# A change to a kernel

A Trainium2 kernel in raw Bass. Each change is traced through the code before it is run; then its result is given, and at the end why.

## The inputs

From the reference program:

~~~python
kernel_name = 'mk_adaln_d2_jaxref_r8_a4f2d6'
~~~

The reference program's inputs, by name, type and shape:

~~~text
L0_attn_q: float32 [8, 512, 128]
L0_attn_wq: float32 [128, 128]
L0_attn_wk: float32 [128, 128]
L0_attn_wv: float32 [128, 128]
L0_attn_wo: float32 [128, 128]
L0_ffn_uzman_embeddings: float32 [8, 128]
L0_ffn_W1: float32 [8, 128, 512]
L0_ffn_b1: float32 [8, 512]
L0_ffn_W2: float32 [8, 512, 128]
L0_ffn_b2: float32 [8, 128]
L0_ffn_onbellek_durumu: float32 [8]
L0_c: float32 [8, 128]
L0_wmod: float32 [128, 768]
L1_attn_W_qkv: float32 [384, 128]
L1_ffn_W1: float32 [8, 128, 512]
L1_ffn_b1: float32 [8, 512]
L1_ffn_W2: float32 [8, 512, 128]
L1_ffn_b2: float32 [8, 128]
L1_ffn_Wr: float32 [128, 8]
L1_ffn_br: float32 [8]
L1_c: float32 [8, 128]
L1_wmod: float32 [128, 768]
~~~

## The kernel

This version passes the check below. Parts that the changes do not touch are left out, as marked.

~~~python
from contextlib import ExitStack
import concourse.bass as bass
from concourse import mybir
P = 128
F32 = mybir.dt.float32
BF16 = mybir.dt.bfloat16
I32 = mybir.dt.int32
ALU = mybir.AluOpType
ACT = mybir.ActivationFunctionType
AX = mybir.AxisListType
NB = 8
S = 512
D = 128
J = S // P
E = 8
HID = 512
HC = HID // P
TOPK = [2, 1]
NR = [2 * E, E]
GROUPS = [(3, 5), (4, 4)]
FIRST = [(0, n) for n, _ in GROUPS]
GT = [[J * n for n in group] for group in GROUPS]
NC = [[TOPK[L] * n for n in GT[L]] for L in (0, 1)]
NT = [[c + E for c in NC[L]] for L in (0, 1)]
ALL = [sum(n) for n in NT]
MAX_GT, MAX_NC, MAX_NT = [max(max(a) for a in x) for x in (GT, NC, NT)]
LEAD = [3, 2]
BIAS = 4
ROUTE_AT = [(1, 0), (1, 1), (1, 2), (1, 3), (2, 0), (2, 1), (2, 3)]
SP, PE, Activation, DVE = (mybir.EngineType.SP, mybir.EngineType.PE, mybir.EngineType.Activation, mybir.EngineType.DVE)
LN_EPS = 1e-5
NORM_EPS = 1e-8
CACHE_BONUS = 0.1
BIG = 3.0e38
MAGIC = 0x5F3759DF
def adaln_kernel(nc, L0_attn_q, L0_attn_wq, L0_attn_wk, L0_attn_wv, L0_attn_wo,
                 L0_ffn_uzman_embeddings, L0_ffn_W1, L0_ffn_b1, L0_ffn_W2, L0_ffn_b2,
                 L0_ffn_onbellek_durumu, L0_c, L0_wmod, L1_attn_W_qkv, L1_ffn_W1, L1_ffn_b1,
                 L1_ffn_W2, L1_ffn_b2, L1_ffn_Wr, L1_ffn_br, L1_c, L1_wmod, out):
    W1_D, W2_D = [L0_ffn_W1, L1_ffn_W1], [L0_ffn_W2, L1_ffn_W2]
    B1_D, B2_D = [L0_ffn_b1, L1_ffn_b1], [L0_ffn_b2, L1_ffn_b2]
    C_D, WMOD_D = [L0_c, L1_c], [L0_wmod, L1_wmod]
    SCALE = [(D / 16) ** -0.5, D ** -0.5]
    xs_d = [nc.dram_tensor(f"xs_scratch{g}", (max(NT[0][g], NT[1][g]) * P, D), F32, kind="Internal").ap() for g in (0, 1)]
    ys_d = [[nc.dram_tensor(f"ys_scratch{L}{g}", (NT[L][g] * P, D), F32, kind="Internal").ap() for g in (0, 1)]
            for L in (0, 1)]
    mod_d = [nc.dram_tensor(f"mod_scratch{L}", (NB, 4 * D), F32, kind="Internal").ap() for L in (0, 1)]
    b2_d = nc.dram_tensor("b2_scratch", (E, D), F32, kind="Internal").ap()
    ctx = ExitStack()
    with ctx:
        def sb(name, shape, dt=F32):
            return ctx.enter_context(nc.sbuf_tensor(name, shape, dt))
        def sem(name):
            return ctx.enter_context(nc.semaphore(name))
        def sem2(name):
            return [sem(f"{name}_{L}") for L in (0, 1)]
        ps_a = ctx.enter_context(nc.psum_tensor("ps_a", [P, 512], F32))
        ps_b = ctx.enter_context(nc.psum_tensor("ps_b", [P, 512], F32))
        ps_s = ctx.enter_context(nc.psum_tensor("ps_s", [P, 2, 512], F32))
        ps_p = ctx.enter_context(nc.psum_tensor("ps_p", [P, 2, 512], F32))
        ps_o = ctx.enter_context(nc.psum_tensor("ps_o", [P, 2, 512], F32))
        X = sb("X", [P, NB * J, D])
        W1 = sb("W1", [P, 4, HID])
        W2 = [sb(f"W2_{L}", [P, E, HC, D]) for L in (0, 1)]
        B2 = [sb(f"B2_{L}", [P, E, D]) for L in (0, 1)]
        MB = sb("MB", [P, NB, 3, D])
        GBB = [sb(f"GBB_{L}", [P, NB, D]) for L in (0, 1)]
        H = sb("H", [P, NB * J, D])
        Hc = sb("Hc", [P, 2, J, D])
        xn = sb("xn", [P, 2, J, D])
        hT = sb("hT", [P, 2, S])
        gT = sb("gT", [P, 2, S])
        V = sb("V", [P, 2, J, D])
        prob = sb("prob", [P, 2, S])
        probT = sb("probT", [P, 2, J, P])
        hT2 = sb("hT2", [P, S])
        sq = sb("sq", [P, J, D])
        xt = sb("xt", [P, 4, D])
        xT = sb("xT", [P, 2, P])
        hTm = sb("hTm", [P, 2, HC, P])
        yt = sb("yt", [P, 4, D])
        yg = sb("yg", [P, 4, 2, D])
        On = yg[:, :, 0, :]
        acc = sb("acc", [P, 2, D])
        A = [sb(f"A_{L}", [P, D]) for L in (0, 1)]
        WvT = [sb(f"WvT_{L}", [P, D]) for L in (0, 1)]
        woT = sb("woT", [P, D])
        WG = sb("WG", [P, 2, D])
        RW = [sb(f"RW_{L}", [P, NR[L]]) for L in (0, 1)]
        caT = [sb(f"caT_{L}", [P, NB]) for L in (0, 1)]
        saT = [sb(f"saT_{L}", [P, NB]) for L in (0, 1)]
        ident = sb("ident", [P, P])
        upper = sb("upper", [P, P], BF16)
        ones = sb("ones", [P, P], BF16)
        rev8 = sb("rev8", [P, E])
        up8 = sb("up8", [P, E])
        thr16 = sb("thr16", [P, MAX_GT])
        iotaT = sb("iotaT", [P, MAX_NT])
        run = [[sb(f"run_{L}{g}", [P, E * NC[L][g]]) for g in (0, 1)] for L in (0, 1)]
        onesf = sb("onesf", [P, E])
        bonus = sb("bonus", [P, E])
        brB = sb("brB", [P, E])
        stats = sb("stats", [P, 2, 2, J, 6])
        mv = sb("mv", [P, 2, NB + 5, J, 2])
        var = sb("var", [P, 3, NB + 5, J])
        rdev = sb("rdev", [P, 3, NB + 5, J])
        newton = sb("newton", [P, 2, 3, J])
        nb1 = sb("nb1", [P, NB, J])
        negm = sb("negm", [P, 8])
        rowsum = sb("rowsum", [P, 8])
        rinv = sb("rinv", [P, 8])
        sims = sb("sims", [P, NB * J, NR[0]])
        score = sb("score", [P, MAX_GT, E])
        rtmp = sb("rtmp", [P, MAX_GT, E])
        cmpt = sb("cmpt", [P, MAX_NT, E])
        M = sb("M", [P, E * MAX_NC])
        Mb = sb("Mb", [P, E * MAX_NC], BF16)
        cum = sb("cum", [P, E * MAX_NC])
        tot = sb("tot", [P, E * MAX_NC])
        row = sb("row", [P, 8, MAX_GT])
        exs = sb("exs", [P, 3, E])
        slotf = sb("slotf", [P, MAX_NC])
        slot = sb("slot", [P, 2, MAX_NC], I32)
        weight = sb("weight", [P, 2, NB * J])
        eidf = sb("eidf", [P, MAX_NT])
        eid = sb("eid", [P, max(ALL)], I32)
        crow = sb("crow", [NB, 4, D])
        silu_c = sb("silu_c", [NB, 3, D])
        scT = sb("scT", [P, NB])
        gate = sb("gate", [NB, 2, D])
        wsm = [sb(f"wsm_{L}", [P, 4 - L, D]) for L in (0, 1)]
        erow = sb("erow", [E, 2, D])
        nte = sb("nte", [E, 8])
        wmod = [sb(f"wmod_{L}", [P, 6 * D]) for L in (0, 1)]
        b1row = sb("b1row", [E * HC, 2, D])
        b1T = [sb(f"b1T_{L}", [P, E * HC]) for L in (0, 1)]
        relu_b1 = sb("relu_b1", [P, E * HC])
        b2row = sb("b2row", [E, D])
        rcol = sb("rcol", [P, 4, E])
        rrow = sb("rrow", [E, D])
        in_small = sem2("in_small")
        in_c, in_w = sem2("in_c"), sem2("in_w")
        in_x = [sem(f"in_x_{b}") for b in range(NB)]
        in_moe = sem2("in_moe")
        consts = sem("consts")
        passed = sem("passed")
        s_act, s_pe, s_dve = sem("setup_act"), sem("setup_pe"), sem("setup_dve")
        rows_ready = sem("rows_ready")
        mod_out, mod_in = sem2("mod_out"), sem2("mod_in")
        b2_out, b2_in = sem("b2_out"), sem("b2_in")
        xs_zero = sem("xs_zero")
        chain = sem("dve_chain")
        pool_chain = sem("pool_chain")
        ln1_ready = sem2("ln1_ready")
        xn_ready = sem2("xn_ready")
        xn_chain = sem2("xn_chain")
        h_tr = sem2("h_tr")
        hT_ready = sem2("hT_ready")
        g_mm = sem2("g_mm")
        gT_ready = sem2("gT_ready")
        v_mm = sem2("v_mm")
        v_ready = sem2("v_ready")
        s_mm = sem2("s_mm")
        negm_ready = sem2("negm_ready")
        exp_done = sem2("exp_done")
        rinv_ready = sem2("rinv_ready")
        pt_mm = sem2("pt_mm")
        pt_ready = sem2("pt_ready")
        pv_mm = sem2("pv_mm")
        o_done = sem2("o_done")
        wg_ready = sem2("wg_ready")
        y_mm = sem("y_mm")
        y_add = sem("y_add")
        hc_ready = sem2("hc_ready")
        hkeep = [[sem(f"hkeep_{L}_{u}") for u in (0, 1)] for L in (0, 1)]
        p_tr = sem2("p_tr")
        hT2_ready = sem2("hT2_ready")
        r_mm = sem2("r_mm")
        r_ready = sem2("r_ready")
        sq_ready = sem("sq_ready")
        m_ready, rank_mm, rank_read, route_done = sem("m_ready"), sem("rank_mm"), sem("rank_read"), sem("route_done")
        gap_ready, gap_exp = sem("gap_ready"), sem("gap_exp")
        scat = [[sem(f"scat_{L}_{g}") for g in (0, 1)] for L in (0, 1)]
        ld = [[sem(f"ld_{L}_{h}") for h in (0, 1)] for L in (0, 1)]
        w1_in = [[sem(f"w1_in_{L}_{r}") for r in range(4)] for L in (0, 1)]
        st = [[sem(f"st_{L}_{h}") for h in (0, 1)] for L in (0, 1)]
        xt_mm = sem2("xt_mm")
        xT_ready = sem2("xT_ready")
        up_mm = sem2("up_mm")
        hTm_ready = sem2("hTm_ready")
        dn_mm = sem2("dn_mm")
        y_ready = sem2("y_ready")
        gat_end = [sem(f"gat_end_{c}") for c in range(GT[1][1])]
        gat = [[sem(f"gat_{L}_{r}") for r in range(4)] for L in (0, 1)]
        comb_chain = sem2("comb_chain")
        comb_done = sem2("comb_done")
        stored = sem("stored")
        paced = {
            "pe": h_tr + g_mm + v_mm + s_mm + pt_mm + pv_mm + [y_mm] + p_tr + r_mm + xt_mm + up_mm + dn_mm,
            "act": hT_ready + gT_ready + v_ready + [sq_ready] + exp_done + pt_ready + [o_done[0]] + hT2_ready + xT_ready + hTm_ready,
            "dve": ln1_ready + negm_ready + rinv_ready + [o_done[1], y_add] + hc_ready + r_ready
                   + y_ready + comb_done,
            "pool": xn_ready + wg_ready,
        }
        def upto(n):
            return min(n, NB)
        def wait_apart(eng, s, value):
            eng.wait_ge(s, value)
            if not isinstance(value, int):
                eng.sem_inc(passed, 1)
        def experts(engine, q):
            return nc.values_load_multi_w_load_instructions(
                eid[0:1, bass.ds(q * 4, 4)], engines=[engine], min_val=0, max_val=E - 1,
                skip_runtime_bounds_check_because="it counts experts up to E - 1")[1]
        def bias(eng, name):
            for s in paced[name]:
                eng.sem_inc(s, BIAS)
        block = ctx.enter_context(nc.Block())
        @block.sync
        def _(sp):
# ... lines 221 to 225 left out
            def load_batch(b):
                sp.dma_start(X[:, b * J:(b + 1) * J, :], L0_attn_q[b].rearrange("(p j) d -> p j d", j=J)).then_inc(in_x[b], 16)
            def load_mods(L):
                sp.dma_start(MB[:, :, :, :].rearrange("p b m d -> p b (m d)"),
                             mod_d[L][:, 0:3 * D].partition_broadcast(P)).then_inc(mod_in[L], 16)
                sp.dma_start(GBB[L][:, :, :], mod_d[L][:, 3 * D:4 * D].partition_broadcast(P)).then_inc(mod_in[L], 16)
# ... lines 232 to 265 left out
            def load(L, g, q, h, first=False):
                if not first:
                    sp.wait_ge(xt_mm[L], BIAS + q * 4 + (2 * h - 2))
                sp.dma_start(xt[:, 2 * h:2 * h + 2, :], rows(xs_d[g], q * 4 + (2 * h - g * NT[L][0]))).then_inc(ld[L][h], 16)
            def weights(L, e, q, r, first=False):
                if not first:
                    sp.wait_ge(up_mm[L], BIAS + q * 4 + (r - 3))
                sp.dma_start(W1[:, r, :], W1_D[L][bass.ds(e, 1), :, :].rearrange("a d h -> d (a h)")).then_inc(w1_in[L][r], 16)
            def store(L, g, q, h):
                sp.wait_ge(y_ready[L], BIAS + q * 4 + (2 * h + 2))
                sp.dma_start(rows(ys_d[L][g], q * 4 + (2 * h - g * NT[L][0])), yt[:, 2 * h:2 * h + 2, :]).then_inc(st[L][h], 16)
            def rows(scratch, t):
                return scratch[bass.ds(t * P, 2 * P), :].rearrange("(k p) d -> p k d", p=P)
            def fetch(L, g, q, g_a=0, g_b=0, stores=2, first=False):
                e = experts(SP, q)
                load(L, g, q, 0, first)
                weights(L, e[0], q, 0, first)
                weights(L, e[1], q, 1, first)
                if stores == 2:
                    store(L, g_a, q - 2, 1)
                load(L, g, q, 1, first)
                weights(L, e[2], q, 2, first)
                weights(L, e[3], q, 3, first)
                if stores:
                    store(L, g_b, q - 1, 0)
            def keep(L, q):
                sp.wait_ge(hc_ready[L], BIAS + q + 1)
                sp.dma_start(H[:, q * J:(q + 1) * J, :], Hc[:, q % 2, :, :]).then_inc(hkeep[L][q % 2], 16)
            sp.wait_ge(xs_zero, 32)
            for L in (0, 1):
                for q in range(NB):
                    keep(L, q)
                NG, NQ = NT[L][0] // 4, ALL[L] // 4
# ... lines 299 to 301 left out
                fetch(L, 0, 1, stores=1)
                with sp.Fori(2, NG, 1) as q:
                    fetch(L, 0, q)
                sp.wait_ge(route_done, 2 * L + 2)
                sp.wait_ge(scat[L][1], 16 * NC[L][1])
                fetch(L, 1, NG)
                fetch(L, 1, NG + 1, 0, 1)
                if L == 0:
                    sp.wait_ge(rows_ready, 3)
                    sp.dma_start(mod_d[1], crow[:, :, :].rearrange("b m d -> b (m d)")).then_inc(mod_out[1], 16)
                    sp.dma_start(b2_d, rrow[:, :]).then_inc(b2_out, 16)
                fetch(L, 1, NG + 2, 1, 1)
                if L == 0:
                    sp.wait_ge(mod_out[1], 16)
                    load_mods(1)
                    sp.wait_ge(b2_out, 16)
                    sp.dma_start(B2[1][:, :, :].rearrange("p e d -> p (e d)"),
                                 b2_d.rearrange("e d -> (e d)").partition_broadcast(P)).then_inc(b2_in, 16)
                with sp.Fori(NG + 3, NQ, 1) as q:
                    fetch(L, 1, q, 1, 1)
                store(L, 1, NQ - 2, 1)
# ... lines 323 to 330 left out
        def _(pe):
# ... lines 332 to 334 left out
            def setup_products(L):
                pe.wait_ge(consts, 3)
                pe.wait_ge(in_w[L], 16 * 4)
                mm(ps_p[:, 0, 0:D], wsm[L][:, 0, :], wsm[L][:, 1, :], start=True, stop=True)
                tr(ps_p[:, 1, 0:D], wsm[L][:, 2, :], ident[:, :])
                pe.wait_ge(s_dve, 5 * L + 1)
                tr(ps_p[:, 1, D:D + NB], silu_c[:, 2, :], ident[0:NB, 0:NB]).then_inc(s_pe, 1)
            def setup_mods(L):
                pe.wait_ge(s_dve, 5 * L + 2)
                mm(ps_p[:, 1, D + NB:D + 2 * NB], wmod[L][:, D:2 * D], scT[:, :], start=True, stop=True)
                mm(ps_p[:, 1, D + 2 * NB:D + 3 * NB], wmod[L][:, 0:D], scT[:, :], start=True, stop=True).then_inc(s_pe, 1)
                mm(rows_bank[L], scT[:, :], wmod[L][:, 2 * D:6 * D], start=True, stop=True).then_inc(s_pe, 1)
            def setup_rest(L):
                pe.wait_ge(in_small[L], 16 * 4)
                last = tr(ps_p[:, 1, 2 * D:2 * D + E * HC], b1row[:, L, :], ident[0:E * HC, 0:E * HC])
                if L == 0:
                    tr(ps_p[:, 1, 3 * D:4 * D], wsm[0][:, 3, :], ident[:, :])
                    pe.wait_ge(s_dve, 4)
                    k = 2 * D + E * HC
                    tr(ps_p[:, 1, k:k + E], erow[:, 0, :], ident[0:E, 0:E])
                    last = tr(ps_p[:, 1, k + E:k + 2 * E], erow[:, 1, :], ident[0:E, 0:E])
                last.then_inc(s_pe, 1)
            def constant_columns():
                pe.wait_ge(in_moe[1], 16)
                pe.wait_ge(s_dve, 10)
                for e in range(E):
                    for c in range(HC):
                        mm(ps_b[:, e:e + 1], W2[1][:, e, c, :], relu_b1[:, e * HC + c:e * HC + c + 1], start=(c == 0), stop=(c == HC - 1))
                tr(ps_b[:, E:2 * E], b2row[:, :], ident[0:E, 0:E]).then_inc(s_pe, 1)
            def constant_rows():
                pe.wait_ge(s_dve, 11)
                tr(ps_b[0:E, D:2 * D], rcol[:, 3, :], ident[:, :]).then_inc(s_pe, 1)
            def head_tr(L, b):
                pe.wait_ge(xn_ready[L], BIAS + b + 1)
                pe.wait_ge(v_ready[L], BIAS + b)
                for j in range(J):
                    last = tr(ps_a[:, j * P:(j + 1) * P], xn[:, b % 2, j, :], ident[:, :])
                last.then_inc(h_tr[L], 1)
            def head_g(L, b):
                pe.wait_ge(hT_ready[L], BIAS + b + 1)
                pe.wait_ge(r_ready[L], BIAS + b - 3)
                if L == 0:
                    pe.wait_ge(y_add, BIAS + b - 2)
                mm(ps_b[:, :], A[L][:, :], hT[:, b % 2, :], start=True, stop=True).then_inc(g_mm[L], 1)
            def head_v(L, b):
                pe.wait_ge(hT_ready[L], BIAS + b + 1)
                pe.wait_ge(hT2_ready[L], BIAS + b - 2)
                if L == 1:
                    pe.wait_ge(wg_ready[1], BIAS + b + 1)
                w = WvT[0][:, :] if L == 0 else WG[:, b % 2, :]
                for j in range(J):
                    last = mm(ps_a[:, j * P:(j + 1) * P], hT[:, b % 2, j * P:(j + 1) * P], w, start=True, stop=True)
                last.then_inc(v_mm[L], 1)
            def scores(L, n):
                b, j = n // J, n % J
                if j == 0:
                    pe.wait_ge(gT_ready[L], BIAS + b + 1)
                pe.wait_ge(exp_done[L], BIAS + n - 1)
                mm(ps_s[:, j % 2, :], gT[:, b % 2, j * P:(j + 1) * P], hT[:, b % 2, :], start=True, stop=True).then_inc(s_mm[L], 1)
            def prob_tr(L, n):
                pe.wait_ge(exp_done[L], BIAS + n + 1)
                pe.wait_ge(pt_ready[L], BIAS + n - 1)
                for c in range(J):
                    last = tr(ps_p[:, n % 2, c * P:(c + 1) * P], prob[:, n % 2, c * P:(c + 1) * P], ident[:, :])
                last.then_inc(pt_mm[L], 1)
            def prob_v(L, n):
                b = n // J
                pe.wait_ge(pt_ready[L], BIAS + n + 1)
                if n % J == 0:
                    pe.wait_ge(v_ready[L], BIAS + b + 1)
                pe.wait_ge(o_done[L], BIAS + n - 1)
                for c in range(J):
                    last = mm(ps_o[:, n % 2, 0:D], probT[:, n % 2, c, :], V[:, b % 2, c, :], start=(c == 0), stop=(c == J - 1))
                last.then_inc(pv_mm[L], 1)
            def out_proj(b):
                pe.wait_ge(o_done[0], BIAS + 4 * b + 4)
                pe.wait_ge(wg_ready[0], BIAS + b + 1)
                pe.wait_ge(r_ready[0], BIAS + b)
                pe.wait_ge(gT_ready[0], BIAS + upto(b + 3))
                for j in range(J):
                    last = mm(ps_b[:, j * P:(j + 1) * P], On[:, j, :], WG[:, b % 2, :], start=True, stop=True)
                last.then_inc(y_mm, 1)
            def post_tr(L, q):
                pe.wait_ge(hc_ready[L], BIAS + q + 1)
                pe.wait_ge(v_ready[L], BIAS + upto(q + 3))
                pe.wait_ge(hT_ready[L], BIAS + upto(q + 4))
                for j in range(J):
                    last = tr(ps_a[:, j * P:(j + 1) * P], Hc[:, q % 2, j, :], ident[:, :])
                last.then_inc(p_tr[L], 1)
            def router(L, q):
                pe.wait_ge(hT2_ready[L], BIAS + q + 1)
                pe.wait_ge(gT_ready[L], BIAS + upto(q + 4))
                if L == 0:
                    pe.wait_ge(y_add, BIAS + q + 1)
                w = NR[L]
                for j in range(J):
                    last = mm(ps_b[:, j * w:(j + 1) * w], hT2[:, j * P:(j + 1) * P], RW[L][:, :], start=True, stop=True)
                last.then_inc(r_mm[L], 1)
            def ranks(L, g):
                n = E * NC[L][g]
                pe.wait_ge(m_ready, 2 * L + g + 1)
                if g == 0:
                    pe.wait_ge(r_ready[L], BIAS + FIRST[L][1] + 1)
                    before, total = ps_b[:, 0:n], ps_b[:, n:2 * n]
                else:
                    before, total = ps_p[:, 0, 0:n], ps_p[:, 1, 0:n]
                mm(before, upper[:, :], Mb[:, 0:n], start=True, stop=True)
                mm(total, ones[:, :], Mb[:, 0:n], start=True, stop=True).then_inc(rank_mm, 1)
            def body(L, b):
                for j in range(J):
                    n = 4 * b + j
                    if j == 0 and b + 1 < NB:
                        head_g(L, b + 1)
                    if j == 1 and b == FIRST[L][1] + 2:
                        pe.wait_ge(rank_read, 2 * L + 1)
                    if j == 1 and b >= 1 and L == 0:
                        out_proj(b - 1)
                    prob_tr(L, n)
                    if j == 0 and b >= 2:
                        post_tr(L, b - 2)
                    if n + 2 < NB * J:
                        scores(L, n + 2)
                    if n >= 1:
                        prob_v(L, n - 1)
                    if j == 0:
                        if b >= 2:
                            router(L, b - 2)
                        if b == FIRST[L][1] + 2:
                            ranks(L, 0)
                    if j == 1 and b + 1 < NB:
                        head_v(L, b + 1)
                    if j == 2 and b + 2 < NB:
                        head_tr(L, b + 2)
            def x_tr(L, q, r):
                if r % 2 == 0:
                    pe.wait_ge(ld[L][r // 2], (q + 1) * 16)
                pe.wait_ge(xT_ready[L], BIAS + q * 4 + r)
                tr(ps_a[:, 0:P], xt[:, r, :], ident[:, :]).then_inc(xt_mm[L], 1)
            def up(L, q, r):
                pe.wait_ge(w1_in[L][r], (q + 1) * 16)
                pe.wait_ge(xT_ready[L], BIAS + q * 4 + (r + 1))
                pe.wait_ge(hTm_ready[L], BIAS + q * 4 + (r - 1))
                for c in range(HC):
                    last = mm(ps_s[:, r % 2, c * P:(c + 1) * P], W1[:, r, c * P:(c + 1) * P], xT[:, r % 2, :], start=True, stop=True)
                last.then_inc(up_mm[L], 1)
            def down(L, q, r, e):
                pe.wait_ge(hTm_ready[L], BIAS + q * 4 + (r + 1))
                pe.wait_ge(y_ready[L], BIAS + q * 4 + (r - 1))
                for c in range(HC):
                    last = mm(ps_o[:, r % 2, 0:D], hTm[:, r % 2, c, :],
                              W2[L][:, bass.ds(e, 1), c, :].rearrange("p a d -> p (a d)"), start=(c == 0), stop=(c == HC - 1))
                last.then_inc(dn_mm[L], 1)
            def quad(L, q, between=(), last=False):
                e = experts(PE, q)
                for r in range(4):
                    if not (last and r >= 2):
                        x_tr(L, q + (r + 2) // 4, (r + 2) % 4)
                    if not (last and r == 3):
                        up(L, q + (r + 1) // 4, (r + 1) % 4)
                    down(L, q, r, e[r])
                    if r < len(between):
                        between[r]()
                    if last and L == 0 and r == 2:
                        pe.wait_ge(xT_ready[0], BIAS + ALL[0])
                        head_tr(1, 0)
                    if last and L == 0 and r == 3:
                        head_g(1, 0)
            setup_products(0)
            setup_mods(0)
            for L in (0, 1):
                NG, NQ = NT[L][0] // 4, ALL[L] // 4
                if L == 0:
                    head_tr(0, 0)
                    head_g(0, 0)
                    setup_rest(0)
                head_v(L, 0)
                scores(L, 0)
                scores(L, 1)
                head_tr(L, 1)
                if L == 0:
                    pe.wait_ge(s_dve, 5)
                for b in range(NB):
                    body(L, b)
                prob_v(L, NB * J - 1)
                post_tr(L, NB - 2)
                router(L, NB - 2)
                if L == 0:
                    out_proj(NB - 1)
                pe.wait_ge(exp_done[L], BIAS + NB * J)
                pe.wait_ge(o_done[L], BIAS + NB * J)
                pe.wait_ge(hT2_ready[L], BIAS + NB - 1)
                pe.wait_ge(in_moe[L], 16 * in_moe_all[L])
                pe.wait_ge(route_done, 2 * L + 1)
                x_tr(L, 0, 0)
                x_tr(L, 0, 1)
                up(L, 0, 0)
                quad(L, 0)
                pe.wait_ge(xT_ready[L], BIAS + 6)
                post_tr(L, NB - 1)
                pe.wait_ge(hT2_ready[L], BIAS + NB)
                quad(L, 1, [lambda: router(L, NB - 1)])
                ranks(L, 1)
                quad(L, 2)
                if L == 0:
                    pe.wait_ge(rank_read, 2)
                    for q, part in enumerate((lambda: setup_products(1), lambda: setup_mods(1), lambda: setup_rest(1),
                                              constant_columns, constant_rows)):
                        quad(0, 3 + q)
                        part()
                if L == 1:
                    with pe.Fori(3, NG, 1) as q:
                        quad(L, q)
                pe.wait_ge(route_done, 2 * L + 2)
                with pe.Fori(NG, NQ - 1, 1) as q:
                    quad(L, q)
                quad(L, NQ - 1, last=True)
                if L == 0:
                    pe.wait_ge(y_ready[0], BIAS + ALL[0])
        @block.gpsimd
        def _(pool):
            bias(pool, "pool")
            g = nc.gpsimd
            steps = [0]
            def link(ins):
                steps[0] += 1
                ins.then_inc(pool_chain, 1)
                pool.wait_ge(pool_chain, steps[0])
            g.memset(H[:, 0:J, :], 0.0).then_inc(consts, 1)
            link(g.memset(ident[:, :], 0.0))
            link(g.affine_select(out=ident[:, :], in_=ident[:, :], compare_op=ALU.not_equal, fill=1.0, base=0,
                                 pattern=[[-1, P]], channel_multiplier=1))
            link(g.memset(ones[:, :], 1.0))
            link(g.affine_select(out=upper[:, :], in_=ones[:, :], compare_op=ALU.is_gt, fill=0.0, base=0,
                                 pattern=[[1, P]], channel_multiplier=-1))
            kw = dict(channel_multiplier=0, allow_small_or_imprecise_dtypes=True)
            link(g.iota(rev8[:, :], pattern=[[-1, E]], base=E, **kw))
            link(g.iota(up8[:, :], pattern=[[1, E]], base=1, **kw))
            link(g.iota(thr16[:, :], pattern=[[P, MAX_GT]], base=0, **kw))
            link(g.iota(iotaT[:, :], pattern=[[1, MAX_NT]], base=0, **kw))
            link(g.memset(onesf[:, :], 1.0))
            for L in (0, 1):
                for k in (0, 1):
                    link(g.memset(run[L][k][:, :], 1.0))
                    last = g.memset(run[L][k][:, :].rearrange("p (e c) -> p e c", e=E)[:, :, 0:1], 0.0)
                last.then_inc(consts, 1)
            def normalise(L, b):
                u = b % 2
                pool.wait_ge(ln1_ready[L], BIAS + b + 1)
                pool.wait_ge(h_tr[L], BIAS + b - 1)
                def wide(stat):
                    return stat.unsqueeze(2).to_broadcast([P, J, D])
                g.tensor_tensor(xn[:, u, :, :], X[:, b * J:(b + 1) * J, :], wide(rdev[:, 1, b + 3 - LEAD[L], :]), ALU.mult).then_inc(xn_chain[L], 1)
                pool.wait_ge(xn_chain[L], b + 1)
                g.tensor_tensor(xn[:, u, :, :], xn[:, u, :, :], wide(nb1[:, b, :]), ALU.add).then_inc(xn_ready[L], 1)
            def scale_weights(L, b):
                pool.wait_ge([y_mm, v_mm[1]][L], BIAS + b - 1)
                g.tensor_tensor(WG[:, b % 2, :], [woT, WvT[1]][L][:, :], MB[:, b, 0, :], ALU.mult).then_inc(wg_ready[L], 1)
            def scatter(L, grp):
                pool.wait_ge(route_done, 2 * L + grp + 1)
                for u in (0, 1):
                    pool.wait_ge(hkeep[L][u], 16 + 16 * ((FIRST[L][grp] + GROUPS[L][grp] + 1 - u) // 2))
                if L == 0 and grp == 0:
                    pool.wait_ge(xs_zero, 32)
                for c in range(NC[L][grp]):
                    g.indirect_dma_start(out=xs_d[grp], out_offset=bass.IndirectOffsetOnAxis(ap=slot[:, grp, c:c + 1], axis=0),
                                         in_=H[:, FIRST[L][grp] * J + c % GT[L][grp], :], in_offset=None).then_inc(scat[L][grp], 16)
            def gather(L, grp, i):
                count = FIRST[L][grp] * J + i
                pool.wait_ge(comb_done[L], BIAS + count - 3)
                for k in range(TOPK[L]):
                    c = i + k * GT[L][grp]
                    g.indirect_dma_start(out=yg[:, i % 4, k, :], out_offset=None, in_=ys_d[L][grp],
                                         in_offset=bass.IndirectOffsetOnAxis(ap=slot[:, grp, c:c + 1], axis=0)).then_inc(gat[L][i % 4], 16)
            def stored_rows(L, grp):
                for h in (0, 1):
                    pool.wait_ge(st[L][h], 16 + 16 * (sum(NT[L][0:grp + 1]) // 4))
            pool.wait_ge(in_x[0], 16)
            normalise(0, 0)
            normalise(0, 1)
            for L in (0, 1):
                if L == 1:
                    normalise(1, 0)
                    normalise(1, 1)
                    pool.wait_ge(mod_in[1], 32)
                    scale_weights(1, 0)
                    scale_weights(1, 1)
                    stored_rows(0, 1)
                    for i in range(J):
                        gather(0, 1, i)
                for b in range(NB):
                    if b + 2 < NB:
                        normalise(L, b + 2)
                    if L == 0 and b == 0:
                        pool.wait_ge(mod_in[0], 32)
                        pool.wait_ge(s_dve, 5)
                    if L == 0 and b + 1 < NB:
                        scale_weights(0, b)
                    if L == 0 and b == NB - 2:
                        scale_weights(0, NB - 1)
                    if L == 1 and b + 2 < NB:
                        scale_weights(1, b + 2)
                    if L == 1:
                        for i in range(b * J + J, min(b * J + 2 * J, GT[0][1])):
                            gather(0, 1, i)
                    if b == FIRST[L][1] + 2:
                        scatter(L, 0)
                scatter(L, 1)
                stored_rows(L, 0)
                for i in range(GT[L][0]):
                    gather(L, 0, i)
                if L == 1:
                    stored_rows(1, 1)
                    for c in range(GT[1][1]):
                        g.indirect_dma_start(out=H[:, c, :], out_offset=None, in_=ys_d[1][1],
                                             in_offset=bass.IndirectOffsetOnAxis(ap=slot[:, 1, c:c + 1], axis=0)).then_inc(gat_end[c], 16)
        @block.scalar
        def _(act):
            bias(act, "act")
            fn = nc.scalar.activation
            def evac(out_, in_):
                return fn(out_, in_, ACT.Copy)
            def setup(L):
                act.wait_ge(in_c[L], 16)
                fn(silu_c[:, 0, :], crow[:, 0, :], ACT.Exp, scale=-1.0).then_inc(s_act, 1)
            def head_h(L, b):
                act.wait_ge(h_tr[L], BIAS + b + 1)
                src = ps_a[:, :].rearrange("p (j t) -> p j t", j=J)
                dst = hT[:, b % 2, :].rearrange("p (t j) -> p j t", j=J) if L == 0 else hT[:, b % 2, :].rearrange("p (j t) -> p j t", j=J)
                fn(dst, src, ACT.Identity, bias=saT[L][:, b:b + 1], scale=caT[L][:, b:b + 1]).then_inc(hT_ready[L], 1)
            def head_g(L, b):
                act.wait_ge(g_mm[L], BIAS + b + 1)
                evac(gT[:, b % 2, :], ps_b[:, :]).then_inc(gT_ready[L], 1)
            def head_v(L, b):
                act.wait_ge(v_mm[L], BIAS + b + 1)
                evac(V[:, b % 2, :, :], ps_a[:, :].rearrange("p (j d) -> p j d", j=J)).then_inc(v_ready[L], 1)
            def exps(L, n):
                act.wait_ge(negm_ready[L], BIAS + n + 1)
                act.wait_ge(pt_mm[L], BIAS + n - 1)
                k = n % 8
                fn(prob[:, n % 2, :], ps_s[:, n % 2, :], ACT.Exp, bias=negm[:, k:k + 1],
                   accum_out=rowsum[:, k:k + 1]).then_inc(exp_done[L], 1)
            def prob_out(L, n):
                act.wait_ge(pt_mm[L], BIAS + n + 1)
                act.wait_ge(pv_mm[L], BIAS + n - 1)
                evac(probT[:, n % 2, :, :], ps_p[:, n % 2, :].rearrange("p (c q) -> p c q", c=J)).then_inc(pt_ready[L], 1)
            def attn_out(n):
                act.wait_ge(pv_mm[0], BIAS + n + 1)
                act.wait_ge(rinv_ready[0], BIAS + n + 1)
                if n % J == 0:
                    act.wait_ge(y_mm, BIAS + n // J)
                k = n % 8
                fn(On[:, n % J, :], ps_o[:, n % 2, 0:D], ACT.Copy, scale=rinv[:, k:k + 1]).then_inc(o_done[0], 1)
            def post(L, q):
                act.wait_ge(p_tr[L], BIAS + q + 1)
                act.wait_ge(r_mm[L], BIAS + q)
                evac(hT2[:, :], ps_a[:, :]).then_inc(hT2_ready[L], 1)
            def squares(q):
                act.wait_ge(hc_ready[0], BIAS + q + 1)
                for j in range(J):
                    last = fn(sq[:, j, :], Hc[:, q % 2, j, :], ACT.Square, accum_out=var[:, 2, q + 5, j:j + 1])
                last.then_inc(sq_ready, 1)
            def body(L, b):
                for j in range(J):
                    n = 4 * b + j
                    if j == 0 and b + 1 < NB:
                        head_g(L, b + 1)
                    prob_out(L, n)
                    if L == 0 and b == FIRST[0][1] + 2 and j == 0:
                        top2_exp(0)
                    if j == 0 and b >= 2:
                        post(L, b - 2)
                    if n + 2 < NB * J:
                        exps(L, n + 2)
                    if L == 0 and j == 0 and b >= 2:
                        squares(b - 2)
                    if L == 0 and n >= 1:
                        attn_out(n - 1)
                    if j == 1 and b + 1 < NB:
                        head_v(L, b + 1)
                    if j == 2 and b + 2 < NB:
                        head_h(L, b + 2)
            def x_out(L, q, r):
                act.wait_ge(xt_mm[L], BIAS + q * 4 + (r + 1))
                act.wait_ge(up_mm[L], BIAS + q * 4 + (r - 1))
                evac(xT[:, r % 2, :], ps_a[:, 0:P]).then_inc(xT_ready[L], 1)
            def hidden(L, q, r, e):
                act.wait_ge(up_mm[L], BIAS + q * 4 + (r + 1))
                act.wait_ge(dn_mm[L], BIAS + q * 4 + (r - 1))
                for c in range(HC):
                    last = fn(hTm[:, r % 2, c, :], ps_s[:, r % 2, c * P:(c + 1) * P], ACT.Gelu if L == 0 else ACT.Relu,
                              bias=b1T[L][:, bass.ds(e * HC + c, 1)])
                last.then_inc(hTm_ready[L], 1)
            def quad(L, q, between=(), last=False):
                e = experts(Activation, q)
                for r in range(4):
                    hidden(L, q, r, e[r])
                    if not (last and r >= 2):
                        x_out(L, q + (r + 2) // 4, (r + 2) % 4)
                    if r < len(between):
                        between[r]()
                    if last and L == 0 and r == 2:
                        act.wait_ge(s_dve, 8)
                        head_h(1, 0)
                    if last and L == 0 and r == 3:
                        head_g(1, 0)
            def top2_exp(g):
                act.wait_ge(gap_ready, g + 1)
                n = GT[0][g]
                fn(row[:, 5, 0:n], row[:, 4, 0:n], ACT.Exp).then_inc(gap_exp, 1)
            setup(0)
            for L in (0, 1):
                if L == 0:
# ... lines 747 to 763 left out
                x_out(L, 0, 1)
                quad(L, 0)
                post(L, NB - 1)
                if L == 0:
                    squares(NB - 1)
                quad(L, 1)
                quad(L, 2, [lambda: top2_exp(1)] if L == 0 else ())
                NG, NQ = NT[L][0] // 4, ALL[L] // 4
                with act.Fori(3, NG, 1) as q:
                    quad(L, q)
                act.wait_ge(route_done, 2 * L + 2)
                with act.Fori(NG, NQ - 1, 1) as q:
                    quad(L, q)
                quad(L, NQ - 1, last=True)
        @block.vector
        def _(dve):
# ... lines 780 to 782 left out
            def link(ins):
                steps[0] += 1
                ins.then_inc(chain, 1)
                dve.wait_ge(chain, steps[0])
            def rsqrt(x, y, t, out_, step):
                step(v.tensor_scalar(y.bitcast(I32), x.bitcast(I32), -0.5, float(MAGIC), ALU.mult, ALU.add))
                for k in range(3):
                    step(v.tensor_tensor(t, y, y, ALU.mult))
                    step(v.scalar_tensor_tensor(t, t, -0.5, x, ALU.mult, ALU.mult))
                    step(v.scalar_tensor_tensor(out_ if k == 2 else y, t, 1.5, y, ALU.add, ALU.mult))
            def silu(L):
                dve.wait_ge(s_act, L + 1)
                link(v.tensor_scalar(silu_c[:, 0, :], silu_c[:, 0, :], 1.0, None, ALU.add))
                link(v.reciprocal(silu_c[:, 1, :], silu_c[:, 0, :]))
                v.tensor_tensor(silu_c[:, 2, :], crow[:, 0, :], silu_c[:, 1, :], ALU.mult).then_inc(s_dve, 1)
            def products_out(L):
                dve.wait_ge(s_pe, 4 * L + 1)
                v.tensor_copy(scT[:, :], ps_p[:, 1, D:D + NB])
                v.tensor_scalar(A[L][:, :], ps_p[:, 0, 0:D], SCALE[L], None, ALU.mult)
                v.tensor_copy(WvT[L][:, :], ps_p[:, 1, 0:D]).then_inc(s_dve, 1)
            def mod_columns(L):
                dve.wait_ge(s_pe, 4 * L + 2)
                v.tensor_scalar(caT[L][:, :], ps_p[:, 1, D + NB:D + 2 * NB], 1.0, None, ALU.add)
                v.tensor_copy(saT[L][:, :], ps_p[:, 1, D + 2 * NB:D + 3 * NB]).then_inc(s_dve, 1)
# ... lines 807 to 825 left out
            def expert_norms():
                dve.wait_ge(in_small[0], 16 * 4)
                link(v.tensor_tensor(erow[:, 1, :], erow[:, 0, :], erow[:, 0, :], ALU.mult))
                link(v.tensor_reduce(nte[:, 0:1], erow[:, 1, :], AX.X, ALU.add))
                rsqrt(nte[:, 0:1], nte[:, 1:2], nte[:, 2:3], nte[:, 3:4], link)
                link(v.tensor_tensor(nte[:, 4:5], nte[:, 3:4], nte[:, 0:1], ALU.mult))
                link(v.tensor_scalar(nte[:, 5:6], nte[:, 4:5], NORM_EPS, None, ALU.add))
                link(v.reciprocal(nte[:, 6:7], nte[:, 5:6]))
                v.tensor_scalar(erow[:, 1, :], erow[:, 0, :], nte[:, 6:7], None, ALU.mult).then_inc(s_dve, 1)
            def rest_out(L):
                dve.wait_ge(s_pe, 4 * L + 4)
                k = 2 * D + E * HC
                if L == 0:
                    v.tensor_copy(woT[:, :], ps_p[:, 1, 3 * D:4 * D])
                    v.tensor_copy(RW[0][:, :], ps_p[:, 1, k:k + 2 * E])
                else:
                    v.tensor_scalar(relu_b1[:, :], ps_p[:, 1, 2 * D:k], 0.0, None, ALU.max)
                v.tensor_copy(b1T[L][:, :], ps_p[:, 1, 2 * D:k]).then_inc(s_dve, 1 + L)
            def constant_columns():
                dve.wait_ge(s_pe, 9)
                link(v.tensor_copy(rcol[:, 0:2, :].rearrange("p a e -> p (a e)"), ps_b[:, 0:2 * E]))
                link(v.tensor_tensor(rcol[:, 2, :], rcol[:, 0, :], rcol[:, 1, :], ALU.add))
                link(v.tensor_reduce(rcol[:, 1, 0:1], rcol[:, 2, :], AX.X, ALU.add))
                v.tensor_tensor(rcol[:, 3, :], rcol[:, 1, 0:1].to_broadcast([P, E]), rcol[:, 0, :], ALU.subtract).then_inc(s_dve, 1)
            def constant_rows():
                dve.wait_ge(s_pe, 10)
                v.tensor_copy(rrow[:, :], ps_b[0:E, D:2 * D]).then_inc(rows_ready, 1)
            def tile(ap, n):
                return ap[:, bass.ds(n, 1), :].rearrange("p a d -> p (a d)")
            def mean_var(kind, b, body):
                for j in range(J):
                    last = v.bn_stats(stats[:, kind, body % 2, j, :], X[:, b * J + j, :])
                link(last)
                for j in range(J):
                    last = v.bn_aggr(mv[:, kind, body + 3, j, :], stats[:, kind, body % 2, j, :])
                link(last)
            def ln1_stats(L, b):
                if L == 0:
                    dve.wait_ge(in_x[b], 16)
                else:
                    dve.wait_ge(comb_done[0], BIAS + (b + 1) * J)
                mean_var(1, b, b - LEAD[L])
            def ln2_stats(L, q):
                dve.wait_ge(*((y_add, BIAS + q + 1) if L == 0 else (o_done[1], BIAS + 4 * q + 4)))
                mean_var(0, q, q + 1)
            def deviations(L, body, ln2, ln1, norm):
                c = body + 3
                for kind, there in ((0, ln2), (1, ln1)):
                    if there:
                        link(v.tensor_scalar(var[:, kind, c, :], mv[:, kind, c, :, 1], LN_EPS, None, ALU.add))
                if norm:
                    dve.wait_ge(sq_ready, BIAS + body - 1)
                kinds = slice([k for k in (0, 1, 2) if (ln2, ln1, norm)[k]][0], 3 if norm else 2 if ln1 else 1)
                rsqrt(var[:, kinds, c, :], newton[:, 0, kinds, :], newton[:, 1, kinds, :], rdev[:, kinds, c, :], link)
                if ln1:
                    v.scalar_tensor_tensor(nb1[:, body + LEAD[L], :], mv[:, 1, c, :, 0], -1.0, rdev[:, 1, c, :],
                                           ALU.mult, ALU.mult).then_inc(ln1_ready[L], 1)
            def ln1(L, b):
                ln1_stats(L, b)
                deviations(L, b - LEAD[L], False, True, False)
# ... lines 886 to 900 left out
            def row_max(L, n):
                dve.wait_ge(s_mm[L], BIAS + n + 1)
                k = n % 8
                v.tensor_reduce(negm[:, k:k + 1], ps_s[:, n % 2, :], AX.X, ALU.max, negate=True).then_inc(negm_ready[L], 1)
            def row_scale(L, n):
                dve.wait_ge(exp_done[L], BIAS + n + 1)
                k = n % 8
                v.reciprocal(rinv[:, k:k + 1], rowsum[:, k:k + 1]).then_inc(rinv_ready[L], 1)
            def attn_out(n):
                dve.wait_ge(pv_mm[1], BIAS + n + 1)
                dve.wait_ge(rinv_ready[1], BIAS + n + 1)
                k = n % 8
                v.scalar_tensor_tensor(X[:, n, :], ps_o[:, n % 2, 0:D], rinv[:, k:k + 1], X[:, n, :],
                                       ALU.mult, ALU.add).then_inc(o_done[1], 1)
            def y_out(b):
                dve.wait_ge(y_mm, BIAS + b + 1)
                xb = X[:, b * J:(b + 1) * J, :]
                v.tensor_tensor(xb, ps_b[:, :].rearrange("p (j d) -> p j d", j=J), xb, ALU.add).then_inc(y_add, 1)
            def router_out(L, q):
                dve.wait_ge(r_mm[L], BIAS + q + 1)
                v.tensor_copy(sims[:, q * J:(q + 1) * J, 0:NR[L]],
                              ps_b[:, 0:J * NR[L]].rearrange("p (j e) -> p j e", j=J)).then_inc(r_ready[L], 1)
# ... lines 923 to 938 left out
            def route(L, g, part):
                n, C = GT[L][g], NC[L][g]
                N = E * C
                T = slice(FIRST[L][g] * J, FIRST[L][g] * J + n)
                done = FIRST[L][g] + GROUPS[L][g]
                three = [P, n, E]
                Mv = M[:, 0:N].rearrange("p (e c) -> p c e", e=E)
                sc, tmp = score[:, 0:n, :], rtmp[:, 0:n, :]
                def r_(k):
                    return row[:, k, 0:n]
                def over_e(x):
                    return x.unsqueeze(2).to_broadcast(three)
                def over_t(x):
                    return x.unsqueeze(1).to_broadcast(three)
                def best(k, to):
                    link(v.tensor_reduce(r_(to), sc, AX.X, ALU.max))
                    link(v.tensor_tensor(tmp, sc, over_e(r_(to)), ALU.is_equal))
                    link(v.tensor_tensor(tmp, tmp, over_t(rev8[:, :]), ALU.mult))
                    link(v.tensor_reduce(r_(1), tmp, AX.X, ALU.max))
                    link(v.tensor_tensor(Mv[:, k * n:(k + 1) * n, :], over_t(rev8[:, :]), over_e(r_(1)), ALU.is_equal))
# ... lines 959 to 1050 left out
            def expert_out(L, q, r, e):
                dve.wait_ge(dn_mm[L], BIAS + q * 4 + (r + 1))
                if r % 2 == 0:
                    dve.wait_ge(st[L][r // 2], 16 + q * 16)
                v.tensor_tensor(yt[:, r, :], ps_o[:, r % 2, 0:D], tile(B2[L], e), ALU.add).then_inc(y_ready[L], 1)
            def quad(L, q, between=(), tiles=None):
                e = experts(DVE, q)
                for r in range(4):
                    expert_out(L, q, r, e[r])
                    if r < len(between):
                        between[r]()
                    if tiles is not None:
                        combine(L, tiles, tiles * 4 + r, r, tiles * 4 + r, tiles + 1)
# ... lines 1064 to 1071 left out
            for L in (0, 1):
                NQ = ALL[L] // 4
                CQ = NQ - GROUPS[L][0] - 1 if L == 1 else NQ - 2 * GROUPS[0][0] - 1
# ... lines 1075 to 1091 left out
                if L == 1:
                    dve.wait_ge(b2_in, 16)
                quad(L, 0)
                quad(L, 1, [lambda: route(L, 1, 0), lambda: (router_out(L, NB - 1), route(L, 1, 1)),
                            lambda: route(L, 1, 2), lambda: route(L, 1, 3)])
                quad(L, 2, [lambda: route(L, 1, 4), lambda: route(L, 1, 5), lambda: route(L, 1, 6)])
                if L == 0:
                    quad(0, 3, [lambda: silu(1)])
                    quad(0, 4, [lambda: products_out(1)])
                    quad(0, 5, [lambda: mod_columns(1), lambda: mod_rows(1, 0), lambda: mod_rows(1, 1)])
                    quad(0, 6, [lambda: rest_out(1)])
                    quad(0, 7, [constant_columns])
                    quad(0, 8, [constant_rows])
                with dve.Fori(3 + 6 * (1 - L), CQ, 1) as q:
                    quad(L, q)
                with dve.Fori(CQ, CQ + GROUPS[L][0], 1) as q:
                    quad(L, q, tiles=q - CQ)
                if L == 0:
                    with dve.Fori(CQ + GROUPS[0][0], NQ - GROUPS[0][0], 1) as q:
                        quad(0, q)
                    for b in range(GROUPS[0][0]):
                        quad(0, NQ - GROUPS[0][0] + b, [lambda: ln1_stats(1, b),
                                                        lambda: deviations(1, b - LEAD[1], False, True, False)])
                    dve.wait_ge(mod_in[1], 32)
                else:
                    quad(1, NQ - 1)
            for c in range(GT[1][1]):
                b, t = FIRST[1][1] + c // J, FIRST[1][1] * J + c
# ... lines 1120 to 1122 left out
_INS = ['L0_attn_q', 'L0_attn_wq', 'L0_attn_wk', 'L0_attn_wv', 'L0_attn_wo', 'L0_ffn_uzman_embeddings', 'L0_ffn_W1',
        'L0_ffn_b1', 'L0_ffn_W2', 'L0_ffn_b2', 'L0_ffn_onbellek_durumu', 'L0_c', 'L0_wmod', 'L1_attn_W_qkv', 'L1_ffn_W1',
        'L1_ffn_b1', 'L1_ffn_W2', 'L1_ffn_b2', 'L1_ffn_Wr', 'L1_ffn_br', 'L1_c', 'L1_wmod']
_OUTS = [((8, 512, 128), 'float32')]
def kernel(**inputs):
    import numpy as _np
    import concourse.bacc as _bacc
    from concourse import mybir as _mybir
    from concourse.bass_utils import run_bass_kernel_spmd as _run
    nc = _bacc.Bacc("TRN2", target_bir_lowering=False, num_devices=1)
    arrays, args = {}, []
    for name in _INS:
        a = _np.ascontiguousarray(inputs[name])
        arrays[f"in_{name}_dram"] = a
        args.append(nc.dram_tensor(f"in_{name}_dram", a.shape, _mybir.dt.from_np(a.dtype), kind="ExternalInput").ap())
    for i, (shape, dtype) in enumerate(_OUTS):
        dt = _mybir.dt.from_np(_np.dtype(dtype))
        args.append(nc.dram_tensor(f"out_{i}_dram", shape, dt, kind="ExternalOutput").ap())
# ... lines 1141 to 1144 left out
~~~

## The check

Each version is built for the chip and then run in the instruction-level simulator with its race detector on. The run must end, and the outputs must be finite and agree with the reference within bounds. A version can fail by a data race, a semaphore race, a deadlock, NaN or inf, wrong values, a read of memory that it has not written, or a refusal by the build. The simulator fills memory that was never written with NaN and refuses most reads of bytes that still belong to an earlier tile.

## Change 1, to the kernel above

~~~diff
--- before.py
+++ after.py
@@ -17,7 +17,7 @@
 HC = HID // P
 TOPK = [2, 1]
 NR = [2 * E, E]
-GROUPS = [(3, 5), (4, 4)]
+GROUPS = [(4, 4), (5, 3)]
 FIRST = [(0, n) for n, _ in GROUPS]
 GT = [[J * n for n in group] for group in GROUPS]
 NC = [[TOPK[L] * n for n in GT[L]] for L in (0, 1)]
@@ -541,9 +541,8 @@
                                               constant_columns, constant_rows)):
                         quad(0, 3 + q)
                         part()
-                if L == 1:
-                    with pe.Fori(3, NG, 1) as q:
-                        quad(L, q)
+                with pe.Fori(3 + 5 * (1 - L), NG, 1) as q:
+                    quad(L, q)
                 pe.wait_ge(route_done, 2 * L + 2)
                 with pe.Fori(NG, NQ - 1, 1) as q:
                     quad(L, q)
~~~

### Trace

1. Hunks in order.
 - `GROUPS` becomes `[(4, 4), (5, 3)]`. GT goes from [[12,20],[16,16]] to [[16,16],[20,12]], NC to [[32,32],[20,12]], NT to [[40,40],[28,20]]. ALL stays [80,48]. FIRST becomes (0,4),(0,5). This moves sizes of M, Mb, cum, tot, slot, run and the scratches, the PSUM columns of `ranks`, and every NG and CQ.
 - The PE's `if L == 1` goes; the loop is `pe.Fori(3 + 5 * (1 - L), NG, 1)` for both layers. It touches xt, W1, ps_a, ps_s, ps_o and their semaphores.

2. PE loop. NG is 40//4 = 10 for L=0 and 28//4 = 7 for L=1. In L=0 the unrolled quads are 0, 1, 2, then `quad(0, 3 + q)` for 3..7, then the loop gives 8, 9, then NG..18, then 19. In L=1: 0, 1, 2, loop 3..6, then 7..10, then 11. Each quad occurs once. The old L=0 had NG=8, so its missing loop would have been empty. No wait was lost.

3. Does `ranks` still fit a bank? For g=0, L=0, n = 8*32 = 256: `ps_b[:, 0:n]` and `ps_b[:, n:2 * n]` end at column 512, exactly one 2 KiB bank. The Trainium skill's PSUM page limits one matmul output to 512 fp32 in a bank; each output has 256. For g=1 the outputs are 256 wide in separate ps_p banks. L=1 has 160 and 96. This fits.

4. Do the late groups still get ranks and scatter? L=1 has FIRST 5, so `b == FIRST[L][1] + 2` is b=7, the last body. There `router(L, b - 2)` is batch 5, and the wait `r_ready[L], BIAS + FIRST[L][1] + 1` asks for 6 batches, which that router supplies. The pool's loop also reaches b=7. `hkeep` asks for (5+1)//2 = 3 and 5//2 = 2 group-0 keeps, above a base of 16. Counts agree.

5. SBUF: MAX_NC falls 40 to 32 and MAX_NT 48 to 40; run totals per layer are unchanged. No growth.

6. L=0 combining on DVE: CQ = 20 - 8 - 1 = 11. Loops give 9..10, 11..14 with `tiles` 0..3, 15, then 16..19. Group 0's gathers follow `stored_rows(L, 0)`, which wants 16+160 on both `st[0]` semaphores, hence stores of quads 0..9. The last one, `store(L, g_a, q - 2, 1)`, is in fetch(11). It follows `weights(L, e[1], q, 1)`, wanting up_mm of BIAS+42, and itself wants y_ready BIAS+40. Both need DVE work only through quad 9 or so. Combining starts after `expert_out(11, 0)`. So L=0 gets through, with less slack than the former CQ=13 against NG=8.

7. The unrolled `ln1_stats(1, b)` now covers b=0..3 instead of 0..2; the fourth uses body 1, mv slot 4. Whether DVE's layer-1 body repeats batch 3 lies in omitted lines, so this remains open.

8. L=1 combining on DVE: `CQ = NQ - GROUPS[L][0] - 1` = 12 - 5 - 1 = 6, while NG = 7. Formerly CQ was 7 and NG 6. DVE loops: 3..5, then q=6..10 with `tiles=q - CQ`, then 11. At q=6, r=0 the order is `expert_out(1, 6, 0)`, then `combine(L, tiles, tiles * 4 + r, ...)` on tile 0. Can tile 0's gather have run?
 - Pool issues `gather(L, 0, i)` only after `stored_rows(L, 0)`: `pool.wait_ge(st[L][h], 16 + 16 * (28 // 4))` = 128.
 - The base of 16 matches `expert_out`, which at quad q wants `16 + q * 16`, that is q earlier stores. So 128 means quads 0..6 stored for both h.
 - `store(1, 0, 6, 1)` waits `y_ready[L], BIAS + 6 * 4 + 4` = BIAS+28, which needs `expert_out(1, 6, 3)`. Even store(6, 0) needs BIAS+26, `expert_out(1, 6, 1)`.
 - Both come after the combine of r=0 in the same DVE stream, with y_ready at BIAS+25.

9. The ring: DVE holds at gat[1][0], pool at st[1], SP at y_ready[1], and y_ready[1] comes from DVE behind the held combine. The old numbers needed quads 0..5 with combining at 7, store(5, 1) being in fetch(7), so no ring existed. The body of `combine` is left out; it consumes yg, whose gathers signal only `gat[L][i % 4]`. A combine without that wait would read yg unordered, another failure.

10. Ranking: the layer-1 ring needs no particular timing and holds on every schedule. The possible repetition of batch 3 in layer 1 would be met earlier but is unseen. PE loop, PSUM and sizes are sound. The forecast is a hang in layer 1's expert phase.

Verdict before the run: it deadlocks (chance of passing: 4 in 100).

### Result

The version deadlocked.

~~~text
DeadlockException: Deadlock detected!
simulate(): machine quiescent with 5 timeline(s) still parked — deadlock:
  Core 0: SP waits for DVE, DVE waits for PL, PL waits for SP.
  The program has branches, so an instruction said to be still to come may never run.
  Core 0: SP is stuck at I-761 (DMACopy, kernel.py:276): y_ready_1 (Sem221) is 29 and must be >= 30. DVE I-12122 (TensorTensor, kernel.py:1054) adds 1 on each pass of its loop, and DVE is stuck in that loop at I-13011; 7 more instructions would add to it.
  Core 0: DVE is stuck at I-13011 (FusedRegOps, just before kernel.py:935): gat_1_0 (Sem238) is 0 and must be >= 16. PL I-6255 (DMACopy, kernel.py:605) would add 16, but comes 2 instructions after I-6252, where PL is stuck; 4 more instructions would add to it.
  Core 0: PL is stuck at I-6252 (EventSemaphore, just before kernel.py:605): st_1_0 (Sem208) is 112 and must be >= 128. SP I-761 (DMACopy, kernel.py:276) would add 16, but SP is stuck at it; 4 more instructions would add to it.
  Core 0: ACT is stuck at I-8660 (EventSemaphore, just before kernel.py:654): xt_mm_1 (Sem211) is 34 and must be >= 35. PE I-5022 (Matmult, kernel.py:472) adds 1 on each pass of its loop, and PE is stuck in that loop at I-12663; 9 more instructions would add to it.
  Core 0: PE is stuck at I-12663 (FusedRegOps, just before kernel.py:484): y_ready_1 (Sem221) is 29 and must be >= 30. DVE I-12122 (TensorTensor, kernel.py:1054) adds 1 on each pass of its loop, and DVE is stuck in that loop at I-13011; 7 more instructions would add to it.
~~~

## Trying a fix

Steps 8 and 9 found it: DVE waits on gat_1_0 (0, needs 16), Pool on st_1_0 (112 = 16 + 6 * 16, needs 128), SP on y_ready_1 (29 = BIAS + 25, needs 30). The new `GROUPS` set CQ to 6; a repair must start combining at quad 7.

~~~diff
--- before.py
+++ after.py
@@ -1071,5 +1071,5 @@
             for L in (0, 1):
                 NQ = ALL[L] // 4
-                CQ = NQ - GROUPS[L][0] - 1 if L == 1 else NQ - 2 * GROUPS[0][0] - 1
+                CQ = NQ - GROUPS[L][0] if L == 1 else NQ - 2 * GROUPS[0][0] - 1
                 row_max(L, 0)
                 row_max(L, 1)
@@ -1113,6 +1113,4 @@
                                                         lambda: deviations(1, b - LEAD[1], False, True, False)])
                     dve.wait_ge(mod_in[1], 32)
-                else:
-                    quad(1, NQ - 1)
             for c in range(GT[1][1]):
                 b, t = FIRST[1][1] + c // J, FIRST[1][1] * J + c
~~~

Combining takes quads 7..11, so the peeled quad 11 goes. `expert_out(1, 6, 3)` then precedes the first combine, and fetch(8) reaches `store(1, 0, 6, 1)`: PE gets up_mm[1] to BIAS + 33 while DVE is held, above the BIAS + 30 wanted. The risk is new: the combine of tile 19 now follows the last y_ready, and the left-out output and layer-1 batch lines may depend on the old split. Chance of passing: 84 in 100.

The patched version passed the check.

The pass confirms that starting layer 1's combining at quad 7 ends the ring and that the left-out output and batch lines accept it; the patched version was not run on a chip. It cures the fault and keeps both new group sizes, giving up the combine-free last quad. "must start combining at quad 7" is too strong: combines placed behind `expert_out(1, 6, 3)` would also free the stores. `CQ` is still not tied to NG: a layer-1 group 0 of 6 gives 6 against 8.

## Why change 1 failed

The rule comes from the code: no queue may wait for stores that need its own later instructions. Before the change, quad 5 had made the last output that the gathers needed, and combining began at quad 7, so a whole quad lay between them. The waits are the program's own and the ring needs no special timing, so a chip would likely hang too (not run).

The trace in hindsight. The forecast of the trace was right. Step 8 decided it, with combining at quad 6 against an NG of 7, and step 9 named the ring as reported.

Step 9 relied on the left-out `combine` for DVE's wait, and the message confirms that wait. Step 7 left open whether layer 1 repeats batch 3; the patched version keeps layer 0 at (4, 4), so that unroll of four passes the check. The same holds for the reduced slack in step 6 and for the PE loop in step 2. Layer 1's (5, 3) split, with its ranks in the last body as step 4 counted, passes as well.

To carry over. When a change moves the quad at which an engine starts consuming gathered rows, or the stores that the gathers wait for, recompute both. Check that every output it needs is made before the first consuming wait on the producing engine's queue.
